# A change to a kernel

A Trainium2 kernel in raw Bass. Each change is traced through the code before it is run; then its result is given, and at the end why.

## The inputs

From the reference program:

~~~python
kernel_name = 'mk_seq_postln_d1_jaxref_r4_7b5d95'
~~~

The reference program's inputs, by name, type and shape:

~~~text
L0_attn_x: float32 [32, 512, 256]
L0_attn_norm1_g: float32 [256]
L0_attn_norm1_b: float32 [256]
L0_attn_in_proj_w: float32 [1024, 256]
L0_attn_conv_w: float32 [512, 1, 4]
L0_attn_conv_b: float32 [512]
L0_attn_x_proj_w: float32 [48, 512]
L0_attn_dt_proj_w: float32 [512, 16]
L0_attn_dt_proj_b: float32 [512]
L0_attn_A_log: float32 [512, 16]
L0_attn_D_param: float32 [512]
L0_attn_out_proj_w: float32 [256, 512]
L0_attn_norm2_g: float32 [256]
L0_attn_norm2_b: float32 [256]
L0_attn_mlp_w1: float32 [512, 256]
L0_attn_mlp_b1: float32 [512]
L0_attn_mlp_w2: float32 [256, 512]
L0_attn_mlp_b2: float32 [256]
L0_ffn_gate_w: float32 [8, 256]
L0_ffn_wg: float32 [8, 128, 256]
L0_ffn_wu: float32 [8, 128, 256]
L0_ffn_wd: float32 [8, 256, 128]
L0_ffn_sg: float32 [128, 256]
L0_ffn_su: float32 [128, 256]
L0_ffn_sd: float32 [256, 128]
~~~

## The kernel

This version passes the check below. Parts that the changes do not touch are left out, as marked.

~~~python
import numpy as np
import concourse.bass as bass
from concourse import mybir
from contextlib import ExitStack
TICKS = 64
def group_sizes(n):
    sizes = []
    for size in (1, 1, 2, 4):
        if n > size:
            sizes.append(size)
            n -= size
    while n:
        sizes.append(min(6, n))
        n -= sizes[-1]
    return sizes[::-1]
AT = {
    "ACT_experts": [125.8349, 126.2786, 128.6914, 129.7322, 133.1345, 133.8168, 136.4565, 138.5684, 141.2255,
        141.2472, 144.8707, 145.174, 146.9989, 148.4336, 152.7768, 154.8916, 157.6147, 160.6303, 161.7127, 162.675,
        167.7438, 168.8768, 173.6123, 175.3521],
    "ACT_finish": [152.1132, 152.6474, 152.6474, 152.8346, 154.7691, 154.7881, 154.9777, 155.2449, 156.499, 156.6221,
        156.6221, 156.6963, 167.925, 168.5433, 169.0152, 169.4621, 169.7055, 169.7055, 170.3904, 170.668, 171.6446,
        171.7721, 173.8009, 174.6068, 192.2694, 194.3961, 194.7513, 196.7923, 197.6055, 199.4175, 199.7463, 200.386,
# ... lines 23 to 120 left out
def build(nc, a, out):
    F32, BF16 = mybir.dt.float32, mybir.dt.bfloat16
    ALU = mybir.AluOpType
    ACT = mybir.ActivationFunctionType
    AX = mybir.AxisListType
    P = 128
    NB, T, D = a["x"].shape
    DI = a["conv_w"].shape[1] * P
    NS = a["A_log"].shape[2]
    NK = a["conv_w"].shape[2]
    NE = a["gate_w"].shape[2]
    NTB, KD, CT = T // P, D // P, DI // P
    R = a["dt_proj_w"].shape[0]
    NX = R + 2 * NS
    E0 = 64
    EPS = 1e-5
    HALF = T // 2
    CH, NBB = 1, 4
    NCH = NS // CH
    STEPS = NS * CT
    NX_IN = 3
    NHB = 9
    OPENED, NACC = (0, NS // 2, NS - 1), 3
    NO = len(OPENED)
    ROW = D + 1
    WIDE = KD * 2 * P + D
    groups = group_sizes(NB)
    NG = len(groups)
# ... lines 149 to 152 left out
    NT = max(tiles)
    CAP = max(groups) * T
    ROOM = CAP + P
    ROWS = NE * ROOM + 28 * P
    NKEPT = 16
    OFF = [groups[g - 2] * T + P if g >= NG - 2 else 0 for g in range(NG)]
    before = [g - 4 if g >= NG - 2 else g - 2 for g in range(NG)]
    pairs_to = [sum(tiles[:g + 1]) // 2 for g in range(NG)]
    PERIODS, PAIRS_MAX, FINS_MAX, NR = NB + 3, 12, 3, 3
# ... lines 162 to 169 left out
        done = min(ready - finished, 1 if b < NB - 9 else 2 if b < NB - 5 else 3)
# ... lines 171 to 177 left out
    with ctx:
        def sb(name, shape, dtype=F32):
            return ctx.enter_context(nc.sbuf_tensor(name, shape, dtype))
        def sem(name):
            return ctx.enter_context(nc.semaphore("s_" + name))
# ... lines 183 to 195 left out
        A = sb("A", [P, CT, NS])
# ... lines 197 to 199 left out
        rank = sb("rank", [P, NTB, NE])
# ... lines 201 to 210 left out
        xs = sb("xs", [P, NTB, ROW])
# ... lines 212 to 218 left out
        squared = sb("squared", [P, D])
        ve = {k: sb(f"ve_{k}", [P, NTB]) for k in ("pre", "mid", "post", "fin")}
        m_half = sb("m_half", [P, NTB])
        rs = {k: sb(f"rs_{k}", [P, NTB]) for k in ("pre", "mid", "post", "fin")}
        nb = {k: sb(f"nb_{k}", [P, NTB]) for k in ("pre", "mid", "post", "fin")}
        mx, sm, top2 = [sb(f"r1_{i}", [P, NTB]) for i in range(3)]
        one1, one2, weight = [sb(f"r8_{i}", [P, NTB, NE]) for i in range(3)]
        ones16, before16 = sb("ones16", [P, P], BF16), sb("before16", [P, P], BF16)
        chosen, prefix = sb("chosen", [P, NTB, NE], BF16), sb("prefix", [P, NTB + 1, NE], BF16)
        slot = sb("slot", [P, 2, NTB])
        slots = sb("slots", [P, NKEPT, 2, NTB], mybir.dt.uint32)
        count, bases = sb("count", [P, NE]), {o: sb(f"base{o}", [P, NE]) for o in sorted(set(OFF))}
        few = sb("few", [P, DI + T])
        M0, B2 = 64, 96
        M_DT = 64
# ... lines 234 to 245 left out
        xsT, ge = sb("xsT", [P, T]), sb("ge", [P, HALF])
        xin = [sb(f"xin{i}", [P, 2, ROW]) for i in range(NR)]
        wx = [sb(f"wx{i}", [P, 2, WIDE]) for i in range(2)]
        fx = sb("fx", [P, NTB, D])
        ps = [ctx.enter_context(nc.psum_tensor(f"ps{i}", [P, 512], F32)) for i in range(8)]
        psA, psH, psP, psE, psG = ps[0:2], ps[2:4], ps[4], ps[5], ps[6:8]
        pr, eq, key, rest, pos = [psG[1][:, P + i * NTB * NE:P + (i + 1) * NTB * NE].rearrange(
            "p (t e) -> p t e", e=NE) for i in range(5)]
        key1, key2 = [psG[1][:, 3 * P + i * NTB:3 * P + (i + 1) * NTB] for i in range(2)]
        B_scratch = nc.dram_tensor("B_scratch", (NB, NS * T), F32, kind="Internal").ap()
        X_slots = [nc.dram_tensor(f"X_slots{i}", (ROWS, ROW), F32, kind="Internal").ap() for i in range(2)]
        Y_slots = [nc.dram_tensor(f"Y_slots{i}", (ROWS, D), F32, kind="Internal").ap() for i in range(2)]
        zeros = nc.dram_tensor("zeros", (P, 2 * ROW), F32, kind="Internal").ap()
        shared = nc.dram_tensor("shared", (NB, P, NTB * D), F32, kind="Internal").ap()
        tok_pre = [dtx[i][:, 0:2, :].rearrange("p a (t d) -> p (a t) d", d=D) for i in range(2)]
# ... lines 261 to 266 left out
        def halves(v):
            v = v[:].rearrange("p a d -> p (a d)")
            return [v[:, i * T * CT // 2:i * T * CT // 2 + WIDE] for i in range(2)]
# ... lines 270 to 272 left out
        def to_finish(f):
            if f >= NB - 2:
                return xt[f % NX_IN]
            return acc[f % 2][:, :, 0:D] if f >= NB - 4 else fx
# ... lines 277 to 286 left out
        s_zeroed, s_consts, s_halved, s_A_exp = sem("zeroed"), sem("consts"), sem("halved"), sem("A_exp")
# ... lines 288 to 297 left out
        s_route, s_silu_s, s_hidden_s = sem("route"), sem("silu_s"), sem("hidden_s")
# ... lines 299 to 305 left out
        s_route_exp, s_tanh_s, s_xsT, s_tanh_e, s_yo = [sem(n) for n in ("route_exp", "tanh_s", "xsT", "tanh_e", "yo")]
# ... lines 307 to 311 left out
        s_h_turned, s_z_mm, s_y_turned, s_out_mm = sem("h_turned"), sem("z_mm"), sem("y_turned"), sem("out_mm")
        s_m1_mm, s_m2_mm, s_gate_mm, s_rank_mm = sem("m1_mm"), sem("m2_mm"), sem("gate_mm"), sem("rank_mm")
        s_up_s, s_down_s, s_xs_turned, s_up_e, s_down_e = [sem(n) for n in ("up_s", "down_s", "xs_turned", "up_e",
                                                                            "down_e")]
        s_up_d, s_tanh_d, s_silu_d, s_hidden_d = [sem(n + "_d") for n in ("up", "tanh", "silu", "hidden")]
        s_down_d, s_summed, s_var_last = sem("down_d"), sem("summed"), sem("var_last")
        NROUTE, NMETA = 21, 18
        loads = [(norm1, "norm1"), (w_in, "in_proj_w"), (conv_w, "conv_w"), (conv_b, "conv_b"), (w_x, "x_proj_w"),
                 (w_dt, "dt_proj_w"), (dt_b, "dt_proj_b"), (A, "A_log"), (D_col, "D_param"), (w_out, "out_proj_w"),
                 (norm2, "norm2"), (w_m1, "mlp_w1"), (b1, "mlp_b1"), (w_m2, "mlp_w2"), (w_gate, "gate_w")]
        NFIRST = 9
        FIRST_WEIGHTS, ALL_WEIGHTS = 16 * NFIRST, 16 * (len(loads) - NFIRST + 2)
        CONSTS = 8 + (1 + len(bases)) * NE + CAP // P + NT
        CLEARS = ROWS // P // 2
        def per_batch(b, j, n):
            return b * n + j + 1
        def scans(b, n, j):
            return (b * NS + n) * CT + j + 1
        def weighs(b, n, t):
            k = sum(o <= n for o in OPENED)
            if n in OPENED:
                return s_weighed0, (b * NO + k - 1) * NTB + t + 1
            return s_weighed, (b * (NS - NO) + n - k) * NTB + t + 1
        def sums(b, n, t):
            if n == NS - 1:
                return dt[b % 2][:, t, :]
            return acc[(b * 2 + sum(o <= n for o in OPENED) - 1) % NACC][:, t, :]
        def gathers(b):
            return 2 * 16 * (b + 1)
        def stores(p, k):
            return 32 * ((p - k) // NR + 1)
        def bank(b, j):
            return psP if b else (psP, psE, psG[0], psG[1])[j]
        def empty(b, n):
            for _ in range(n):
                yield b
        block = ctx.enter_context(nc.Block())
        @block.sync
        def _(sp):
            def rows(b):
                sp.dma_start(xt[b % NX_IN][:], a["x"][b].rearrange("(t p) d -> p t d", p=P)).then_inc(
                    s_x_in[b % NX_IN], 16)
# ... lines 354 to 362 left out
            def inputs():
                for b in range(1, NB):
                    yield b
                    if b >= NX_IN:
                        sp.wait_ge(s_kept, (b - NX_IN + 1) * 16)
                    rows(b)
            def behind():
                yield 0
                sp.wait_ge(s_consts, CONSTS)
                sp.dma_start(zeros, xin[0][:].rearrange("p a d -> p (a d)")).then_inc(s_zeros, 16)
                for i in range(2):
                    yield 0
                    sp.dma_start(X_slots[i][NE * ROOM:ROWS, :].rearrange("(p a) d -> p a d", p=P), xin[0][:, 0, :].rearrange(
                        "p (o d) -> p o d", o=1).broadcast_to([P, (ROWS - NE * ROOM) // P, ROW])).then_inc(s_behind, 16)
            def clear():
                for i in range(2):
                    rows = Y_slots[i].rearrange("(p n a) d -> p n (a d)", p=P, a=2)
                    for k in range(CLEARS):
                        yield first[i] + groups[i] * k // CLEARS
                        if (i, k) == (0, 0):
                            sp.wait_ge(s_zeros, 16)
                        sp.dma_start(rows[:, k, :], zeros[:, 0:2 * D]).then_inc(s_Y_cleared[i], 16)
            def B_rows():
                for b in range(NB):
                    yield b
                    sp.wait_ge(s_dbc, b + 1)
                    sp.dma_start(B_scratch[b].rearrange("(n t) -> n t", t=T), dbc[R:R + NS, :]).then_inc(s_B_out, 16)
            def B_spread():
                for g in range(NB * NCH):
                    b, ch = divmod(g, NCH)
                    yield b
                    if g >= NBB:
                        sp.wait_ge(s_dBx, (g - NBB + 1) * CH * 2)
                    sp.wait_ge(s_B_out, 16 * (b + 1))
                    sp.dma_start(Bbc[g % NBB][:].rearrange("p n t -> p (n t)"),
                                 B_scratch[b:b + 1, ch * CH * T:(ch + 1) * CH * T].broadcast_to([P, CH * T])).then_inc(
                        s_B_in[g % NBB], 16)
            def pad(g):
                sp.wait_ge(s_meta, (g + 1) * NMETA)
                if g < 2:
                    sp.wait_ge(s_Y_cleared[g], CLEARS * 16)
                    sp.wait_ge(s_zeros, 16)
                    sp.wait_ge(s_behind, 32)
                for e in range(NE):
                    r = sp.value_load(ends[g % 2][0:1, e:e + 1], min_val=0, max_val=ROWS - P)
                    sp.dma_start(X_slots[g % 2][bass.ds(r, P), :], zeros[:, 0:ROW]).then_inc(s_padded[g % 2], 16)
            def all_rows(g):
                sp.wait_ge(s_scattered, (first[g] + groups[g]) * 2 * NTB * 16)
                sp.wait_ge(s_padded[g % 2], (g // 2 + 1) * NE * 16)
            def last():
                for e in range(NE):
                    yield NB - 1
                    if e == 0:
                        sp.wait_ge(s_scan, (NB - 1) * STEPS)
                        sp.wait_ge(s_out_mm, (NB - 1) * 2)
                        sp.wait_ge(s_kept, (NB - 2) * 16)
                    sp.dma_start(w_dense[e], a["experts"][e]).then_inc(s_w_dense, 16)
# ... lines 420 to 479 left out
        def _(pool):
            pool.memset(ident[:], 0.0).then_inc(s_zeroed, 1)
            pool.memset(before16[:], 1.0).then_inc(s_zeroed, 1)
            pool.memset(m_half[:], -0.5).then_inc(s_consts, 1)
            pool.memset(ones16[:], 1.0).then_inc(s_consts, 1)
            pool.memset(xin[0][:], 0.0).then_inc(s_consts, 1)
            pool.memset(prefix[:, 0, :], 0.0).then_inc(s_consts, 1)
            for e in range(NE):
                pool.memset(rank[:, :, e:e + 1], float(NE - e)).then_inc(s_consts, 1)
                for o in bases:
                    pool.memset(bases[o][:, e:e + 1], float(e * ROOM + o)).then_inc(s_consts, 1)
            pool.wait_ge(s_zeroed, 2)
            pool.affine_select(out=ident[:], in_=ident[:], compare_op=ALU.not_equal, fill=1.0, base=0,
                               pattern=[[-1, P]], channel_multiplier=1).then_inc(s_consts, 1)
            pool.affine_select(out=before16[:], in_=before16[:], compare_op=ALU.is_ge, fill=0.0, base=-1,
                               pattern=[[1, P]], channel_multiplier=-1).then_inc(s_consts, 1)
            pool.wait_ge(s_consts, CONSTS)
            def normed(k, n, s_var, s_rstd, s_norm, b):
                pool.wait_ge(s_total[k], (n + 1) * NTB)
                pool.tensor_scalar(less[k][:], total[k][:], -1.0 / D, None, ALU.mult).then_inc(s_less[k], 1)
                yield b
                pool.wait_ge(s_squares[k], (n + 1) * NTB)
                if n:
                    pool.wait_ge(s_norm, n * NTB)
                pool.tensor_scalar(ve[k][:], squares[k][:], 1.0 / D, EPS, ALU.mult, ALU.add).then_inc(s_var, 1)
                pool.wait_ge(s_var, n + 1)
                pool.tensor_tensor(rs[k][:], ve[k][:], m_half[:], ALU.pow).then_inc(s_rstd, 1)
                pool.wait_ge(s_rstd, n * 2 + 1)
                pool.tensor_tensor(nb[k][:], less[k][:], rs[k][:], ALU.mult).then_inc(s_rstd, 1)
            def pre():
                for b in range(NB):
                    yield b
                    yield from normed("pre", b, s_var_pre, s_rstd_pre, s_norm_pre, b)
                    for h, j0 in enumerate(range(0, CT, 2)):
# ... lines 514 to 517 left out
                        pool.tensor_tensor(dt[b % 2][:, two, :], dt[b % 2][:, two, :],
                                           dtx[b % 2][:, two, :], ALU.add).then_inc(s_dt_sum, 1)
                        pool.wait_ge(s_dt_sum, per_batch(b, h, 2))
                        pool.wait_ge(s_silu_x, b + 1)
                        pool.tensor_tensor(dtx[b % 2][:, two, :], dt[b % 2][:, two, :], xc[b % 2][:, two, :],
                                           ALU.mult).then_inc(s_dtx, 1)
            def scan():
                for u in range(NB * NS * 2):
                    b, n, h = u // (2 * NS), u // 2 % NS, u % 2
                    g = b * NCH + n // CH
                    yield b
                    pool.wait_ge(s_B_in[g % NBB], (g // NBB + 1) * 16)
                    pool.wait_ge(s_dtx, per_batch(b, h, 2))
                    if u >= 3:
                        pool.wait_ge(s_scan, (u - 2) * 2)
                    pool.tensor_tensor(dBx[u % 3][:], dtx[b % 2][:, 2 * h:2 * h + 2, :],
                                       Bbc[g % NBB][:, n % CH:n % CH + 1, :].broadcast_to([P, 2, T]),
                                       ALU.mult).then_inc(s_dBx, 1)
            def post():
                for b in range(NB):
# ... lines 538 to 541 left out
                    if b:
                        pool.wait_ge(s_norm_post, b * NTB)
                    pool.tensor_scalar(ve["post"][:], mv[:, :, 1], EPS, None, ALU.add).then_inc(s_var_post, 1)
                    pool.tensor_scalar(nb["post"][:], mv[:, :, 0], -1.0, None, ALU.mult).then_inc(s_var_post, 1)
                    pool.wait_ge(s_var_post, (b + 1) * 2)
# ... lines 547 to 552 left out
                    for c in range(2):
                        if c:
                            yield b
                            pool.wait_ge(s_scattered, (b * 2 + 1) * NTB * 16)
                            pool.tensor_scalar(xs[:, :, D], top2[:], 1.0, None, ALU.mult).then_inc(s_second, 1)
                        for t in range(NTB):
                            yield b
# ... lines 560 to 608 left out
        def _(act):
# ... lines 610 to 612 left out
            def square(k, n, src, b, s_var, spare):
                for t in range(NTB):
                    yield b
                    if t == 0:
                        act.wait_ge(s_less[k], n + 1)
                        if n:
                            act.wait_ge(s_var, n)
                    if k == "fin" and t:
                        act.wait_ge(s_squares[k], n * NTB + t)
                    act.activation(spare(t), src(t), ACT.Square, bias=less[k][:, t:t + 1],
                                   accum_out=squares[k][:, t:t + 1]).then_inc(s_squares[k], 1)
            def pre():
                for b in range(NB):
# ... lines 626 to 679 left out
                    act.wait_ge(s_dt_abs, (b + 1) * CT)
                    act.activation(dtx[s2][:], dtx[s2][:], ACT.Exp, scale=-1.0).then_inc(s_dt_exp, 1)
                    act.wait_ge(s_dt_exp, b + 1)
                    act.activation(dtx[s2][:], dtx[s2][:], ACT.Ln, bias=1.0).then_inc(s_dt_ln, 1)
            def scan():
                for s in range(NB * STEPS):
                    b, n, j = s // STEPS, s // CT % NS, s % CT
                    yield b
                    if s >= 2:
                        act.wait_ge(s_scan, s - 1)
                    act.wait_ge(s_dt_sum, per_batch(b, j // 2, 2))
                    act.activation(psA[s % 2][:], dt[b % 2][:, j, :], ACT.Exp, scale=A[:, j, n:n + 1]).then_inc(s_dA, 1)
            def weigh():
                for b in range(NB):
# ... lines 694 to 704 left out
            def post():
                for b in range(NB):
# ... lines 707 to 749 left out
                                       scale=rs["post"][:, t:t + 1], bias=nb["post"][:, t:t + 1]).then_inc(s_norm_post, 1)
                    for k in range(KD):
                        yield b
                        act.wait_ge(s_x2_turned, per_batch(b, k, KD))
                        act.activation(mT[:, k, :], psG[k][:], ACT.Copy).then_inc(s_x2T, 1)
                    yield b
                    act.wait_ge(s_route, b * NROUTE + 2)
                    act.activation(pr, pr, ACT.Exp).then_inc(s_route_exp, 1)
                    for q in range(2):
                        yield b
                        act.wait_ge(s_up_s, per_batch(b, q, 2))
                        act.activation(gs[q], psG[0][:, 0:HALF], ACT.Tanh, scale=0.5).then_inc(s_tanh_s, 1)
                        yield b
                        act.wait_ge(s_down_s, per_batch(b, q, 2))
# ... lines 764 to 787 left out
            def results():
                for b in range(PERIODS):
                    for p in pairs_in[b]:
                        if p is None:
                            yield from empty(b, 2)
                            continue
                        for i in range(2):
                            yield b
                            act.wait_ge(s_down_e, p + 1)
                            act.activation(xin[p % NR][:, i, 0:D], psE[:, i * D:(i + 1) * D], ACT.Copy,
                                           scale=xin[p % NR][:, i, D:ROW]).then_inc(s_yo, 1)
            def last():
                for e in range(NE):
                    yield NB - 1
                    act.wait_ge(s_up_d, e + 1)
                    act.activation(hs[e][:], ps_up[e % 2][0][:], ACT.Tanh, scale=0.5).then_inc(s_tanh_d, 1)
# ... lines 804 to 834 left out
        def _(pe):
            pe.wait_ge(s_first, FIRST_WEIGHTS)
            pe.wait_ge(s_consts, CONSTS)
            def pre():
                for b in range(NB):
# ... lines 840 to 883 left out
            def turn():
                for w in range(NB * NS * NTB):
                    n, t = divmod(w, NTB)
                    yield w // (NS * NTB)
                    if w >= 2:
                        pe.wait_ge(*weighs((w - 2) // (NS * NTB), (w - 2) // NTB % NS, (w - 2) % NTB))
                    pe.wait_ge(s_scan, n * CT + CT)
                    for j in range(CT):
                        i = pe.transpose(psH[w % 2][:, j * P:(j + 1) * P],
                                         hs[(n * CT + j) % NHB][:, t * P:(t + 1) * P], ident[:])
                    i.then_inc(s_h_turned, 1)
            def post():
                for b in range(NB):
# ... lines 897 to 991 left out
                    for q in range(2):
# ... lines 993 to 998 left out
                                              stop=(k == KD - 1))
                        i.then_inc(s_up_s, 1)
                        if q == 0 and b == NB - 1:
                            yield from empty(b, 1)
                        elif q == 0:
                            yield b
                            pe.wait_ge(s_route, (b + 1) * NROUTE)
                            pe.matmul(psG[1][:, 64:64 + (NTB + 1) * NE], ones16[:], prefix[:].rearrange("p t e -> p (t e)"),
                                      start=True, stop=False, skip_group_check=True)
                            pe.matmul(psG[1][:, 64:64 + NTB * NE], before16[:], chosen[:].rearrange("p t e -> p (t e)"),
                                      start=False, stop=True, skip_group_check=True).then_inc(s_rank_mm, 1)
                        yield b
                        pe.wait_ge(s_hidden_s, per_batch(b, q, 2))
                        if (b, q) == (0, 0):
                            pe.wait_ge(s_halved, 1)
                        for t in range(2):
                            pe.matmul(psG[0][:, t * D:(t + 1) * D], gs[q][:, t * P:(t + 1) * P], ws_d, start=True, stop=False,
# ... lines 1016 to 1057 left out
            def results():
                for b in range(PERIODS):
                    for p in pairs_in[b]:
                        if p is None:
                            yield from empty(b, 1)
                            continue
                        yield b
                        pe.wait_ge(s_hidden_e, p + 1)
                        for m in range(2):
                            i = pe.matmul(psE[:, m * D:(m + 1) * D], ge[:, m * P:(m + 1) * P],
                                          wx[p % 2][:, m, KD * 2 * P:WIDE], start=True, stop=True)
                        i.then_inc(s_down_e, 1)
# ... lines 1070 to 1104 left out
        def _(dve):
# ... lines 1106 to 1110 left out
            for k in range(NT):
                dve.memset(tile_no[:, k:k + 1], float(k)).then_inc(s_consts, 1)
            dve.wait_ge(s_first, FIRST_WEIGHTS)
            dve.wait_ge(s_A_exp, 1)
            dve.tensor_scalar(A[:], A[:], -1.0, None, ALU.mult).then_inc(s_negated, 1)
            dve.wait_ge(s_consts, CONSTS)
            for j in range(CT):
                dve.tensor_scalar(D_diag[:, j, :], ident[:], D_col[:, j:j + 1], None, ALU.mult).then_inc(s_diag, 1)
            def pre():
                for b in range(NB):
                    c = xc[b % 2]
                    for j in range(CT):
                        for s in range(1, NK):
# ... lines 1124 to 1128 left out
                            dve.scalar_tensor_tensor(out=c[:, j, s:], in0=bank(b, j)[:, 0:T - s],
                                                     scalar=conv_w[:, j, NK - 1 - s:NK - s], in1=c[:, j, s:],
                                                     op0=ALU.mult, op1=ALU.add).then_inc(s_tap, 1)
            def scan():
                for s in range(NB * STEPS):
                    yield s // STEPS
                    dve.wait_ge(s_dA, s + 1)
                    dve.wait_ge(s_dBx, s // 2 + 1)
                    if s >= NHB:
                        dve.wait_ge(s_h_turned, ((s - NHB) // CT + 1) * NTB)
                    dve.tensor_tensor_scan(hs[s % NHB][:], psA[s % 2][:], dBx[s // 2 % 3][:, s % 2, :], 0.0,
                                           ALU.mult, ALU.add).then_inc(s_scan, 1)
            def weigh():
                for b in range(NB):
                    for n in range(NS):
                        if n in OPENED:
                            continue
                        for t in range(NTB):
# ... lines 1147 to 1153 left out
                            dve.scalar_tensor_tensor(out=o, in0=psH[w % 2][:], scalar=C_tok[b % 2][:, t, n:n + 1],
                                                     in1=o, op0=ALU.mult, op1=ALU.add).then_inc(s_weighed, 1)
            def norm(b):
                for t in range(NTB):
                    yield b
                    if t % 2 == 0:
                        dve.wait_ge(s_m2_mm, per_batch(b, t // 2, 2))
                    if t == 0 and b:
                        dve.wait_ge(s_norm_post, b * NTB)
                    dve.bn_stats(stats[:, t, :], psG[t // 2][:, t % 2 * D:(t % 2 + 1) * D]).then_inc(s_bn_post, 1)
                yield b
                dve.wait_ge(s_bn_post, (b + 1) * NTB)
                for t in range(NTB):
                    dve.bn_aggr(mv[:, t, :], stats[:, t, :]).then_inc(s_mean_post, 1)
            def hidden(b, q):
                yield b
                if (b, q) == (0, 0):
                    dve.wait_ge(s_weights, ALL_WEIGHTS)
                    dve.tensor_scalar(ws_d, ws_d, 0.5, None, ALU.mult).then_inc(s_halved, 1)
                dve.wait_ge(s_tanh_s, per_batch(b, q, 2))
                dve.scalar_tensor_tensor(out=gs[q], in0=gs[q], scalar=1.0, in1=psG[0][:, 0:HALF], op0=ALU.add,
                                         op1=ALU.mult).then_inc(s_silu_s, 1)
                dve.wait_ge(s_silu_s, per_batch(b, q, 2))
                dve.tensor_tensor(gs[q], gs[q], psG[0][:, HALF:T], ALU.mult).then_inc(s_hidden_s, 1)
            def post():
                def wide(v):
                    return v.rearrange("p (t o) -> p t o", o=1).broadcast_to([P, NTB, NE])
                for b in range(NB):
# ... lines 1182 to 1184 left out
                        dve.wait_ge(s_y_turned, per_batch(b, j, CT))
                        dve.wait_ge(s_silu_z, b + 1)
                        dve.tensor_tensor(c[:, j, :], psG[j % 2][:], post_tmp[:, j, :], ALU.mult).then_inc(s_gated, 1)
                    yield from norm(b)
                    done = b * NROUTE
                    lg = psG[1][:, 0:NTB * NE].rearrange("p (t e) -> p t e", e=NE)
                    rk = psG[1][:, 64:64 + NTB * NE].rearrange("p (t e) -> p t e", e=NE)
                    top1 = xs[:, :, D:ROW].rearrange("p t o -> p (t o)")
                    yield b
                    dve.wait_ge(s_gate_mm, b + 1)
                    dve.tensor_reduce(mx[:], lg, AX.X, ALU.max).then_inc(s_route, 1)
                    dve.wait_ge(s_route, done + 1)
                    dve.tensor_tensor(pr, lg, wide(mx[:]), ALU.subtract).then_inc(s_route, 1)
                    yield b
                    dve.wait_ge(s_route_exp, b + 1)
                    dve.tensor_reduce(sm[:], pr, AX.X, ALU.add).then_inc(s_route, 1)
                    dve.wait_ge(s_route, done + 3)
                    dve.reciprocal(sm[:], sm[:]).then_inc(s_route, 1)
                    dve.wait_ge(s_route, done + 4)
                    yield b
                    dve.scalar_tensor_tensor(out=pr, in0=pr, scalar=0.5, in1=wide(sm[:]), op0=ALU.mult,
                                             op1=ALU.mult).then_inc(s_route, 1)
                    dve.wait_ge(s_route, done + 5)
                    if b:
                        dve.wait_ge(s_scattered, b * 2 * NTB * 16)
                    dve.tensor_reduce(top1, pr, AX.X, ALU.max).then_inc(s_route, 1)
                    dve.wait_ge(s_route, done + 6)
                    dve.tensor_tensor(eq, pr, xs[:, :, D:ROW].broadcast_to([P, NTB, NE]), ALU.is_equal).then_inc(s_route, 1)
                    dve.wait_ge(s_route, done + 7)
                    yield b
                    dve.tensor_tensor(key, eq, rank[:], ALU.mult).then_inc(s_route, 1)
                    dve.wait_ge(s_route, done + 8)
                    dve.tensor_reduce(key1, key, AX.X, ALU.max).then_inc(s_route, 1)
                    dve.wait_ge(s_route, done + 9)
                    dve.tensor_tensor(one1[:], rank[:], wide(key1), ALU.is_equal).then_inc(s_route, 1)
                    dve.wait_ge(s_route, done + 10)
                    yield b
                    dve.scalar_tensor_tensor(out=rest, in0=one1[:], scalar=-2.0, in1=pr, op0=ALU.mult,
                                             op1=ALU.add).then_inc(s_route, 1)
                    dve.wait_ge(s_route, done + 11)
                    dve.tensor_reduce(top2[:], rest, AX.X, ALU.max).then_inc(s_route, 1)
                    dve.wait_ge(s_route, done + 12)
                    dve.tensor_tensor(eq, rest, wide(top2[:]), ALU.is_equal).then_inc(s_route, 1)
                    dve.wait_ge(s_route, done + 13)
                    yield b
                    dve.tensor_tensor(key, eq, rank[:], ALU.mult).then_inc(s_route, 1)
                    dve.wait_ge(s_route, done + 14)
                    dve.tensor_reduce(key2, key, AX.X, ALU.max).then_inc(s_route, 1)
                    dve.wait_ge(s_route, done + 15)
                    dve.tensor_tensor(one2[:], rank[:], wide(key2), ALU.is_equal).then_inc(s_route, 1)
                    dve.wait_ge(s_route, done + 16)
                    if b == NB - 1:
                        yield b
                        dve.tensor_tensor(key, one1[:], xs[:, :, D:ROW].broadcast_to([P, NTB, NE]), ALU.mult).then_inc(
                            s_combined, 1)
                        dve.tensor_tensor(weight[:], one2[:], wide(top2[:]), ALU.mult).then_inc(s_combined, 1)
                        dve.wait_ge(s_combined, 2)
                        dve.tensor_tensor(weight[:], key, weight[:], ALU.add).then_inc(s_combined, 1)
                        yield from hidden(b, 0)
                        yield from empty(b, 2)
                        yield from hidden(b, 1)
                        continue
                    yield b
                    dve.tensor_tensor(chosen[:], one1[:], one2[:], ALU.add).then_inc(s_route, 1)
                    for t in range(NTB):
                        dve.wait_ge(s_route, done + 17 + t)
                        dve.tensor_tensor(prefix[:, t + 1, :], prefix[:, t, :], chosen[:, t, :], ALU.add).then_inc(
                            s_route, 1)
                    yield from hidden(b, 0)
                    g, start = group[b], b == first[group[b]]
                    yield b
                    dve.wait_ge(s_rank_mm, b + 1)
                    if b:
                        dve.wait_ge(s_count, b)
                    counts = bases[OFF[g]] if start else count
                    dve.tensor_tensor(pos, rk, counts[:].rearrange("p (o e) -> p o e", o=1).broadcast_to([P, NTB, NE]),
                                      ALU.add).then_inc(s_slot_at, 1)
                    dve.wait_ge(s_slot_at, b * 5 + 1)
                    dve.tensor_tensor(count[:], psG[1][:, 64 + NTB * NE:64 + (NTB + 1) * NE], counts[:], ALU.add).then_inc(
                        s_count, 1)
                    dve.tensor_tensor(key, pos, one1[:], ALU.mult).then_inc(s_slot_at, 1)
                    dve.wait_ge(s_slot_at, b * 5 + 2)
                    dve.tensor_tensor(eq, pos, one2[:], ALU.mult).then_inc(s_slot_at, 1)
                    yield b
                    dve.tensor_reduce(slot[:, 0, :], key, AX.X, ALU.add).then_inc(s_slot_at, 1)
                    dve.wait_ge(s_slot_at, b * 5 + 3)
                    dve.tensor_reduce(slot[:, 1, :], eq, AX.X, ALU.add).then_inc(s_slot_at, 1)
                    dve.wait_ge(s_slot_at, b * 5 + 5)
                    dve.tensor_scalar(slots[:, b % NKEPT, :, :], slot[:], 1.0, None, ALU.mult).then_inc(s_slot, 2)
                    yield from hidden(b, 1)
            def experts():
                for b in range(PERIODS):
                    for p in pairs_in[b]:
                        if p is None:
                            yield from empty(b, 1)
                            continue
                        yield b
                        dve.wait_ge(s_tanh_e, p + 1)
                        dve.scalar_tensor_tensor(out=ge[:], in0=ge[:], scalar=1.0, in1=psE[:, 0:HALF], op0=ALU.add,
                                                 op1=ALU.mult).then_inc(s_silu_e, 1)
                        dve.wait_ge(s_silu_e, p + 1)
                        dve.tensor_tensor(ge[:], ge[:], psE[:, HALF:T], ALU.mult).then_inc(s_hidden_e, 1)
            def last():
                for s in range(NE + 1):
# ... lines 1289 to 1296 left out
                    if s:
# ... lines 1298 to 1303 left out
                        for t in range(NTB):
                            if e:
                                dve.wait_ge(s_summed, (e - 1) * NTB + t + 1)
                            dve.scalar_tensor_tensor(out=y_dense[:, t, :], in0=ps_down[e % 2][t // 2][:, t % 2 * D:(t % 2 + 1) * D],
                                                     scalar=weight[:, t, e:e + 1], in1=y_dense[:, t, :], op0=ALU.mult,
                                                     op1=ALU.add).then_inc(s_summed, 1)
                for t in range(NTB):
                    dve.wait_ge(s_summed, (NE - 1) * NTB + t + 1)
# ... lines 1312 to 1317 left out
            def meta():
                for g in range(NG - 1):
                    yield from group_tiles(g, first[g] + groups[g] - 1)
            def group_tiles(g, b):
                done, w = g * NMETA, where[g % 2]
                def by_expert(v):
                    return v.rearrange("p (o e) -> p o e", o=1).broadcast_to([1, NT, NE])
# ... lines 1325 to 1330 left out
                dve.tensor_scalar(ends[g % 2], count[M0:M0 + 1, :], 1.0, None, ALU.mult).then_inc(s_meta, 1)
                dve.tensor_tensor(cum0, count[M0:M0 + 1, :], bases[OFF[g]][M0:M0 + 1, :], ALU.subtract).then_inc(s_meta, 1)
                dve.wait_ge(s_meta, done + 2)
                dve.tensor_tensor(over, cum0.rearrange("p (e o) -> p e o", o=1).broadcast_to([1, NE, CAP // P]),
# ... lines 1335 to 1363 left out
def lay_out(i):
    def tiles(w):
        k, m = w.shape
        return w.reshape(k // 128, 128, m).transpose(1, 0, 2)
    def cols(v):
        return v.reshape(-1, 128).T
    g = {k: np.asarray(v) for k, v in i.items()}
    L = lambda k: g["L0_attn_" + k]
    E = lambda k: g["L0_ffn_" + k]
# ... lines 1373 to 1384 left out
def kernel(**inputs):
    import concourse.bacc as bacc
    from concourse.bass_utils import run_bass_kernel_spmd
    nc = bacc.Bacc("TRN2", target_bir_lowering=False, num_devices=1)
    arrays, aps = {}, {}
    for name, v in lay_out(inputs).items():
        v = np.ascontiguousarray(v)
        arrays[f"in_{name}"] = v
        aps[name] = nc.dram_tensor(f"in_{name}", v.shape, mybir.dt.from_np(v.dtype), kind="ExternalInput").ap()
    out = nc.dram_tensor("out", aps["x"].shape, mybir.dt.float32, kind="ExternalOutput").ap()
    build(nc, aps, out)
    return run_bass_kernel_spmd(nc, [arrays], core_ids=[0]).results[0]["out"]
~~~

## The check

Each version is built for the chip and then run in the instruction-level simulator with its race detector on. The run must end, and the outputs must be finite and agree with the reference within bounds. A version can fail by a data race, a semaphore race, a deadlock, NaN or inf, wrong values, a read of memory that it has not written, or a refusal by the build. The simulator fills memory that was never written with NaN and refuses most reads of bytes that still belong to an earlier tile.

## Change 1, to the kernel above

~~~diff
--- before.py
+++ after.py
@@ -222,9 +222,10 @@
         rs = {k: sb(f"rs_{k}", [P, NTB]) for k in ("pre", "mid", "post", "fin")}
         nb = {k: sb(f"nb_{k}", [P, NTB]) for k in ("pre", "mid", "post", "fin")}
         mx, sm, top2 = [sb(f"r1_{i}", [P, NTB]) for i in range(3)]
-        one1, one2, weight = [sb(f"r8_{i}", [P, NTB, NE]) for i in range(3)]
+        one1, one2, rest = [sb(f"r8_{i}", [P, NTB, NE]) for i in range(3)]
+        weight = rest
         ones16, before16 = sb("ones16", [P, P], BF16), sb("before16", [P, P], BF16)
-        chosen, prefix = sb("chosen", [P, NTB, NE], BF16), sb("prefix", [P, NTB + 1, NE], BF16)
+        chosen = sb("chosen", [P, NTB + 1, NE], BF16)
         slot = sb("slot", [P, 2, NTB])
         slots = sb("slots", [P, NKEPT, 2, NTB], mybir.dt.uint32)
         count, bases = sb("count", [P, NE]), {o: sb(f"base{o}", [P, NE]) for o in sorted(set(OFF))}
@@ -249,9 +250,11 @@
         fx = sb("fx", [P, NTB, D])
         ps = [ctx.enter_context(nc.psum_tensor(f"ps{i}", [P, 512], F32)) for i in range(8)]
         psA, psH, psP, psE, psG = ps[0:2], ps[2:4], ps[4], ps[5], ps[6:8]
-        pr, eq, key, rest, pos = [psG[1][:, P + i * NTB * NE:P + (i + 1) * NTB * NE].rearrange(
-            "p (t e) -> p t e", e=NE) for i in range(5)]
-        key1, key2 = [psG[1][:, 3 * P + i * NTB:3 * P + (i + 1) * NTB] for i in range(2)]
+        eq, key, pos = [psG[1][:, P + i * NTB * NE:P + (i + 1) * NTB * NE].rearrange(
+            "p (t e) -> p t e", e=NE) for i in range(3)]
+        less1, less2, key1, key2 = [psG[1][:, 2 * P + i:2 * P + j] for i, j in (
+            (0, NTB * NE), (NTB * NE, NTB * NE + NTB), (64, 64 + NTB), (72, 72 + NTB))]
+        both, pr = [psG[1][:, i * P:i * P + NTB * NE + NTB] for i in (2, 3)]
         B_scratch = nc.dram_tensor("B_scratch", (NB, NS * T), F32, kind="Internal").ap()
         X_slots = [nc.dram_tensor(f"X_slots{i}", (ROWS, ROW), F32, kind="Internal").ap() for i in range(2)]
         Y_slots = [nc.dram_tensor(f"Y_slots{i}", (ROWS, D), F32, kind="Internal").ap() for i in range(2)]
@@ -315,7 +318,7 @@
                                                                             "down_e")]
         s_up_d, s_tanh_d, s_silu_d, s_hidden_d = [sem(n + "_d") for n in ("up", "tanh", "silu", "hidden")]
         s_down_d, s_summed, s_var_last = sem("down_d"), sem("summed"), sem("var_last")
-        NROUTE, NMETA = 21, 18
+        NROUTE, NCHOSEN, NMETA = 16, 12, 18
         loads = [(norm1, "norm1"), (w_in, "in_proj_w"), (conv_w, "conv_w"), (conv_b, "conv_b"), (w_x, "x_proj_w"),
                  (w_dt, "dt_proj_w"), (dt_b, "dt_proj_b"), (A, "A_log"), (D_col, "D_param"), (w_out, "out_proj_w"),
                  (norm2, "norm2"), (w_m1, "mlp_w1"), (b1, "mlp_b1"), (w_m2, "mlp_w2"), (w_gate, "gate_w")]
@@ -483,7 +486,7 @@
             pool.memset(m_half[:], -0.5).then_inc(s_consts, 1)
             pool.memset(ones16[:], 1.0).then_inc(s_consts, 1)
             pool.memset(xin[0][:], 0.0).then_inc(s_consts, 1)
-            pool.memset(prefix[:, 0, :], 0.0).then_inc(s_consts, 1)
+            pool.memset(chosen[:, 0, :], 0.0).then_inc(s_consts, 1)
             for e in range(NE):
                 pool.memset(rank[:, :, e:e + 1], float(NE - e)).then_inc(s_consts, 1)
                 for o in bases:
@@ -753,8 +756,8 @@
                         act.wait_ge(s_x2_turned, per_batch(b, k, KD))
                         act.activation(mT[:, k, :], psG[k][:], ACT.Copy).then_inc(s_x2T, 1)
                     yield b
-                    act.wait_ge(s_route, b * NROUTE + 2)
-                    act.activation(pr, pr, ACT.Exp).then_inc(s_route_exp, 1)
+                    act.wait_ge(s_route, b * NROUTE + 7)
+                    act.activation(pr, both, ACT.Exp).then_inc(s_route_exp, 1)
                     for q in range(2):
                         yield b
                         act.wait_ge(s_up_s, per_batch(b, q, 2))
@@ -1002,11 +1005,14 @@
                             yield from empty(b, 1)
                         elif q == 0:
                             yield b
-                            pe.wait_ge(s_route, (b + 1) * NROUTE)
-                            pe.matmul(psG[1][:, 64:64 + (NTB + 1) * NE], ones16[:], prefix[:].rearrange("p t e -> p (t e)"),
-                                      start=True, stop=False, skip_group_check=True)
-                            pe.matmul(psG[1][:, 64:64 + NTB * NE], before16[:], chosen[:].rearrange("p t e -> p (t e)"),
-                                      start=False, stop=True, skip_group_check=True).then_inc(s_rank_mm, 1)
+                            pe.wait_ge(s_route, b * NROUTE + NCHOSEN)
+                            for n in range(NTB):
+                                pe.matmul(psG[1][:, 64 + n * NE:64 + (NTB + 1) * NE], ones16[:],
+                                          chosen[:, 0:NTB + 1 - n, :].rearrange("p t e -> p (t e)"), start=(n == 0),
+                                          stop=False, skip_group_check=True)
+                            pe.matmul(psG[1][:, 64:64 + NTB * NE], before16[:],
+                                      chosen[:, 1:NTB + 1, :].rearrange("p t e -> p (t e)"), start=False, stop=True,
+                                      skip_group_check=True).then_inc(s_rank_mm, 1)
                         yield b
                         pe.wait_ge(s_hidden_s, per_batch(b, q, 2))
                         if (b, q) == (0, 0):
@@ -1188,53 +1194,54 @@
                     yield from norm(b)
                     done = b * NROUTE
                     lg = psG[1][:, 0:NTB * NE].rearrange("p (t e) -> p t e", e=NE)
+                    lm = less1.rearrange("p (t e) -> p t e", e=NE)
                     rk = psG[1][:, 64:64 + NTB * NE].rearrange("p (t e) -> p t e", e=NE)
                     top1 = xs[:, :, D:ROW].rearrange("p t o -> p (t o)")
                     yield b
                     dve.wait_ge(s_gate_mm, b + 1)
                     dve.tensor_reduce(mx[:], lg, AX.X, ALU.max).then_inc(s_route, 1)
                     dve.wait_ge(s_route, done + 1)
-                    dve.tensor_tensor(pr, lg, wide(mx[:]), ALU.subtract).then_inc(s_route, 1)
+                    dve.tensor_tensor(lm, lg, wide(mx[:]), ALU.subtract).then_inc(s_route, 1)
+                    dve.wait_ge(s_route, done + 2)
+                    yield b
+                    dve.scalar_tensor_tensor(out=key, in0=lm, scalar=0.0, in1=rank[:], op0=ALU.is_equal,
+                                             op1=ALU.mult).then_inc(s_route, 1)
+                    dve.wait_ge(s_route, done + 3)
+                    dve.tensor_reduce(key1, key, AX.X, ALU.max).then_inc(s_route, 1)
+                    dve.wait_ge(s_route, done + 4)
+                    dve.tensor_tensor(one1[:], rank[:], wide(key1), ALU.is_equal).then_inc(s_route, 1)
+                    dve.wait_ge(s_route, done + 5)
+                    yield b
+                    dve.scalar_tensor_tensor(out=rest[:], in0=one1[:], scalar=-1e30, in1=lm, op0=ALU.mult,
+                                             op1=ALU.add).then_inc(s_route, 1)
+                    dve.wait_ge(s_route, done + 6)
+                    dve.tensor_reduce(less2, rest[:], AX.X, ALU.max).then_inc(s_route, 1)
+                    dve.wait_ge(s_route, done + 7)
+                    dve.tensor_tensor(eq, rest[:], wide(less2), ALU.is_equal).then_inc(s_route, 1)
+                    dve.wait_ge(s_route, done + 8)
+                    yield b
+                    dve.tensor_tensor(key, eq, rank[:], ALU.mult).then_inc(s_route, 1)
+                    dve.wait_ge(s_route, done + 9)
+                    dve.tensor_reduce(key2, key, AX.X, ALU.max).then_inc(s_route, 1)
+                    dve.wait_ge(s_route, done + 10)
+                    dve.tensor_tensor(one2[:], rank[:], wide(key2), ALU.is_equal).then_inc(s_route, 1)
+                    dve.wait_ge(s_route, done + 11)
+                    yield b
+                    dve.tensor_tensor(chosen[:, 1:NTB + 1, :], one1[:], one2[:], ALU.add).then_inc(s_route, 1)
                     yield b
                     dve.wait_ge(s_route_exp, b + 1)
-                    dve.tensor_reduce(sm[:], pr, AX.X, ALU.add).then_inc(s_route, 1)
-                    dve.wait_ge(s_route, done + 3)
+                    dve.tensor_reduce(sm[:], pr[:, 0:NTB * NE].rearrange("p (t e) -> p t e", e=NE), AX.X, ALU.add).then_inc(s_route, 1)
+                    dve.wait_ge(s_route, done + 13)
                     dve.reciprocal(sm[:], sm[:]).then_inc(s_route, 1)
-                    dve.wait_ge(s_route, done + 4)
-                    yield b
-                    dve.scalar_tensor_tensor(out=pr, in0=pr, scalar=0.5, in1=wide(sm[:]), op0=ALU.mult,
-                                             op1=ALU.mult).then_inc(s_route, 1)
-                    dve.wait_ge(s_route, done + 5)
+                    dve.wait_ge(s_route, done + 14)
                     if b:
                         dve.wait_ge(s_scattered, b * 2 * NTB * 16)
-                    dve.tensor_reduce(top1, pr, AX.X, ALU.max).then_inc(s_route, 1)
-                    dve.wait_ge(s_route, done + 6)
-                    dve.tensor_tensor(eq, pr, xs[:, :, D:ROW].broadcast_to([P, NTB, NE]), ALU.is_equal).then_inc(s_route, 1)
-                    dve.wait_ge(s_route, done + 7)
-                    yield b
-                    dve.tensor_tensor(key, eq, rank[:], ALU.mult).then_inc(s_route, 1)
-                    dve.wait_ge(s_route, done + 8)
-                    dve.tensor_reduce(key1, key, AX.X, ALU.max).then_inc(s_route, 1)
-                    dve.wait_ge(s_route, done + 9)
-                    dve.tensor_tensor(one1[:], rank[:], wide(key1), ALU.is_equal).then_inc(s_route, 1)
-                    dve.wait_ge(s_route, done + 10)
-                    yield b
-                    dve.scalar_tensor_tensor(out=rest, in0=one1[:], scalar=-2.0, in1=pr, op0=ALU.mult,
-                                             op1=ALU.add).then_inc(s_route, 1)
-                    dve.wait_ge(s_route, done + 11)
-                    dve.tensor_reduce(top2[:], rest, AX.X, ALU.max).then_inc(s_route, 1)
-                    dve.wait_ge(s_route, done + 12)
-                    dve.tensor_tensor(eq, rest, wide(top2[:]), ALU.is_equal).then_inc(s_route, 1)
-                    dve.wait_ge(s_route, done + 13)
-                    yield b
-                    dve.tensor_tensor(key, eq, rank[:], ALU.mult).then_inc(s_route, 1)
-                    dve.wait_ge(s_route, done + 14)
-                    dve.tensor_reduce(key2, key, AX.X, ALU.max).then_inc(s_route, 1)
+                    dve.tensor_scalar(top1, sm[:], 0.5, None, ALU.mult).then_inc(s_route, 1)
                     dve.wait_ge(s_route, done + 15)
-                    dve.tensor_tensor(one2[:], rank[:], wide(key2), ALU.is_equal).then_inc(s_route, 1)
-                    dve.wait_ge(s_route, done + 16)
+                    dve.tensor_tensor(top2[:], pr[:, NTB * NE:NTB * NE + NTB], top1, ALU.mult).then_inc(s_route, 1)
                     if b == NB - 1:
                         yield b
+                        dve.wait_ge(s_route, done + 16)
                         dve.tensor_tensor(key, one1[:], xs[:, :, D:ROW].broadcast_to([P, NTB, NE]), ALU.mult).then_inc(
                             s_combined, 1)
                         dve.tensor_tensor(weight[:], one2[:], wide(top2[:]), ALU.mult).then_inc(s_combined, 1)
@@ -1244,12 +1251,6 @@
                         yield from empty(b, 2)
                         yield from hidden(b, 1)
                         continue
-                    yield b
-                    dve.tensor_tensor(chosen[:], one1[:], one2[:], ALU.add).then_inc(s_route, 1)
-                    for t in range(NTB):
-                        dve.wait_ge(s_route, done + 17 + t)
-                        dve.tensor_tensor(prefix[:, t + 1, :], prefix[:, t, :], chosen[:, t, :], ALU.add).then_inc(
-                            s_route, 1)
                     yield from hidden(b, 0)
                     g, start = group[b], b == first[group[b]]
                     yield b
~~~

### Trace

1. The diff, in order.
- Allocations: `rest` becomes an SBUF tensor, `weight = rest` aliases it, `prefix` goes, and `chosen` grows to `[P, NTB + 1, NE]` in BF16.
- PSUM views in `psG[1]`: `eq, key, pos` move; `less1, less2, key1, key2, both, pr` are placed anew.
- Counts: `NROUTE` goes from 21 to 16, and `NCHOSEN` is 12.
- Pool: the memset now targets `chosen[:, 0, :]`.
- ACT: Exp waits for `b * NROUTE + 7`, reads `both` and writes `pr`.
- PE: the rank product becomes NTB matmuls with `ones16` plus one with `before16`, after a wait for 12.
- DVE: the routing works on logits; the exponential is consumed late. The prefix loop is removed.

2. Sizes. `x` has the shape `[32, 512, 256]`, so T = 512 and NTB = 4. The column 64 + 5·NE and the name `r8_` fit NE = 8. Then `eq` is at 128..160, `key` at 160..192, `pos` at 192..224, `less1` at 256..288, `less2` at 288..292, `key1` at 320..324, `key2` at 328..332, and `pr` at 384..420. `both` is 256..292, exactly `less1` plus `less2`. The rank product uses 64..104 and the logits 0..32. Nothing overlaps by bytes.

3. Is each operand legal? The Trainium skill (PSUM page) allows one PSUM tensor input per VectorE instruction. The first `key` takes `lm` from PSUM and `rank` from SBUF. `rest` takes `one1` from SBUF and `lm`. `eq` takes `rest[:]` from SBUF and `less2` from PSUM. `top2` takes `pr` and the SBUF `top1`. The `lm` subtraction takes `lg` and the SBUF `mx`. All PSUM writes are fp32. Every form is legal.

4. Is the arithmetic right? The maximum entry of `lm` is 0, so `is_equal` 0 times `rank` selects the first maximum through `key1`. `rest` puts -1e30 on it, and `less2` is the second logit less the first. Exp gives e2 and the terms of the sum. `top1` = 0.5/sum, and `top2` = e2·0.5/sum. These match the old weights, and -1e30 times 0 is finite.

5. Rank product. For n = 0 the output is 64..104 with `chosen[:, 0:5]`; for n = 1 it is 72..104 with `chosen[:, 0:4]`; for n = 3 it is 88..104 with `chosen[:, 0:2]`. Block m receives chosen rows m, m-1, ..., with row 0 zero. Block 4 gets rows 4, 3, 2, 1: the total. Block 0 gets zero. Only n = 0 has `start`, and it covers all 40 columns, so later matmuls add. The values equal the old prefix.

6. Who writes `chosen` before PE reads it? Row 0 comes from Pool, counted once in `CONSTS`, which PE waits for. Rows 1..4 come from DVE increment 12. For batch b + 1 the rewrite follows `dve.wait_ge(s_rank_mm, b + 1)` in batch b. Ordered.

7. Count of `s_route`: lg's maximum 1, subtraction 2, key 3, key1 4, one1 5, rest 6, less2 7, eq 8, key 9, key2 10, one2 11, chosen 12, sm 13, reciprocal 14, top1 15, top2 16. This agrees with 16 per batch: batch 1 starts at 16. Could increment 13 meet PE's wait for 12? Both come from DVE, a strict FIFO engine, so 12 stands first.

8. Is `top2` settled before Pool copies it? Its increment 16 is not waited for in an ordinary batch, but later DVE instructions, up to `s_slot`, follow it on the same queue. Pool's first wait in `post` is left out. The last batch waits for `done + 16`. The overwrite in batch b follows the `s_scattered` wait, so earlier readers are done.

9. Cycle of waits? DVE stops at `s_route_exp` after increment 12; ACT needs only 7 and PE only 12. Neither depends on something DVE issues afterwards within this block. No cycle closes here, though placement by `weave` is left out.

10. Yields per batch of the routing part: formerly 7, then hidden 1, rank and reduce 2, hidden 1, making 11; the last batch had 7 + 1 + 2 + 1 = 11. Now an ordinary batch has 6 + 1 + 2 + 1 = 10, the last 11. The `AT` lists do not change in the diff. What `weave` does with a missing slot is left out, so this remains only a risk.

11. ACT against DVE in `psG[1]`. Formerly, after increment 2, DVE's next access to the bank stood behind `dve.wait_ge(s_route_exp, b + 1)`. Now increment 7 releases ACT, which reads 256..292 and writes 384..420. The same increment releases `dve.tensor_tensor(eq, rest[:], wide(less2), ...)`, which reads 288..292 and writes 128..160. Then `key`, `key2` and `one2` also touch the bank. Does anything separate Exp from these? The wait for `s_route_exp` now comes after increment 12. ACT waits only for 7. Hence at b = 0, and in every batch, Exp and increment 8 are unordered in one bank and all quadrants. The byte sets are disjoint or read-only together, but the PSUM page of the Trainium skill states that ScalarE and VectorE in one bank and quadrant collide, even at disjoint columns and even read against read.

12. PE against the others. PE's wait is now 12 instead of the whole batch. The rank matmuls write 64..104 of `psG[1]`, while DVE's `sm` reduce and `top2` read `pr` at 384..420 in the same bank. Neither `s_route_exp` nor increments 13 to 16 appear in PE's wait. DVE's later wait for `s_rank_mm` comes after those reads, so it cannot order them. This is a second unordered pair of the same kind.

13. Weighing. Values, counts and byte-level order hold. The faults are the bank overlaps: Exp beside `eq`, then the rank matmuls beside the reads of `pr`. Both are permitted in every batch, and the first pair is released by the very same increment. The slot mismatch is less certain. The forecast is a PSUM bank conflict, with the reservation that disjoint bytes may escape if the two never overlap in the simulated time.

Verdict before the run: it fails with a data race (chance of passing: 36 in 100).

### Result

The version failed with a data race.

~~~text
PsumBankConflict: PSUM bank conflict (core 0): Activation READ(ps7) and the earlier DVE WRITE(ps7) both use PSUM bank 7, partitions 0-31, and nothing orders them: the earlier instruction is DVE instruction #323 and engine Activation is only synchronized with DVE instructions through #322.
Prior Instruction I-61857 : DVE TensorTensor wait:S[s_route]>=7 out=[dt.float32@ps7_set+128:[[512, 128], [1, 32]]] in=[dt.float32@r8_2_set:[[32, 128], [1, 32]], dt.float32@ps7_set+288:[[512, 128], [1, 4], [0, 8]]] op=AluOpType.is_equal  update:S[s_route]++1
Current Instruction I-24586 : ACT Activation wait:S[s_route]>=7 out=[dt.float32@ps7_set+384:[[512, 128], [1, 36]]] in=[dt.float32@ps7_set+256:[[512, 128], [1, 36]], 0, 1, 0] func=ActivationFunctionType.Exp  update:S[s_route_exp]++1
~~~

## Trying a fix

Step 11 found the reported pair: DVE's `eq` writes `ps7` at 128 while ACT's Exp reads it at 256, both after `s_route` 7. Step 12 names its twin, the rank matmuls beside the reads of `pr`. DVE must wait for Exp before `eq`, and PE for all of `NROUTE`. The slot missing in step 10 is restored too.

~~~diff
--- before.py
+++ after.py
@@ -319,5 +319,5 @@
         s_up_d, s_tanh_d, s_silu_d, s_hidden_d = [sem(n + "_d") for n in ("up", "tanh", "silu", "hidden")]
         s_down_d, s_summed, s_var_last = sem("down_d"), sem("summed"), sem("var_last")
-        NROUTE, NCHOSEN, NMETA = 16, 12, 18
+        NROUTE, NMETA = 16, 18
         loads = [(norm1, "norm1"), (w_in, "in_proj_w"), (conv_w, "conv_w"), (conv_b, "conv_b"), (w_x, "x_proj_w"),
                  (w_dt, "dt_proj_w"), (dt_b, "dt_proj_b"), (A, "A_log"), (D_col, "D_param"), (w_out, "out_proj_w"),
@@ -1006,5 +1006,5 @@
                         elif q == 0:
                             yield b
-                            pe.wait_ge(s_route, b * NROUTE + NCHOSEN)
+                            pe.wait_ge(s_route, (b + 1) * NROUTE)
                             for n in range(NTB):
                                 pe.matmul(psG[1][:, 64 + n * NE:64 + (NTB + 1) * NE], ones16[:],
@@ -1218,4 +1218,5 @@
                     dve.tensor_reduce(less2, rest[:], AX.X, ALU.max).then_inc(s_route, 1)
                     dve.wait_ge(s_route, done + 7)
+                    dve.wait_ge(s_route_exp, b + 1)
                     dve.tensor_tensor(eq, rest[:], wide(less2), ALU.is_equal).then_inc(s_route, 1)
                     dve.wait_ge(s_route, done + 8)
@@ -1230,5 +1231,4 @@
                     dve.tensor_tensor(chosen[:, 1:NTB + 1, :], one1[:], one2[:], ALU.add).then_inc(s_route, 1)
                     yield b
-                    dve.wait_ge(s_route_exp, b + 1)
                     dve.tensor_reduce(sm[:], pr[:, 0:NTB * NE].rearrange("p (t e) -> p t e", e=NE), AX.X, ALU.add).then_inc(s_route, 1)
                     dve.wait_ge(s_route, done + 13)
@@ -1252,4 +1252,5 @@
                         yield from hidden(b, 1)
                         continue
+                    yield b
                     yield from hidden(b, 0)
                     g, start = group[b], b == first[group[b]]
~~~

Exp starts after increment 7, and DVE touches `psG[1]` again only after `s_route_exp`. PE enters the bank after increment 16, behind every read of `pr`. The extra yield gives ordinary batches their former 11 slots, so `hidden` and the rank wait likely keep their places. The remaining risk is a deadlock through the interleaving that is left out: ACT now holds at Exp for increment 7 instead of 2. The run reached Exp once, which speaks against it. Chance of passing: 77 in 100.

The patched version passed the check.

The run confirms that both bank pairs are ordered and that the interleaving, partly left out, does not deadlock; nothing was run on a chip. The patch cures the fault. It gives up Exp beside increment 8 and the rank matmuls' start at 12. The added `yield b` rests on the left-out `weave`; no run shows it was needed.

## Why change 1 failed

The deciding rule is in the message (one bank, nothing orders them) and on the Trainium skill's PSUM page: ScalarE and VectorE accesses to one bank and quadrant at the same time collide even at disjoint columns, raising `PSUM_COLLISION`, mostly with wrong reads or dropped writes. Before the change, DVE's next routing access after increment 2 stood behind `s_route_exp`. Results on a chip can be harmed, since one increment releases both instructions; not run.

The trace in hindsight. The forecast was right, and step 11 decided it. Step 13's reservation, "disjoint bytes may escape if the two never overlap", is false for this check: the message objects to missing order, although the columns are disjoint. Step 13's "Both are permitted in every batch" is also false for the second pair: in the last batch PE takes `yield from empty(b, 1)` and issues no rank matmuls, so only the first pair occurs there. Step 12's second fault follows from the printed waits but is not named by the message, and PE's lines before the rank matmuls and the interleaving are partly left out, so no run shows it; the patched version orders this pair by the wait for `(b + 1) * NROUTE`. Step 10's doubt rested on the left-out `weave`. The patched version restores the slot in the same run. Step 8 partly rested on left-out `post` lines.

To carry over. When a wait on another engine is moved later, or its count is lowered, so that work overlaps, list every PSUM access that can now run beside the other engine's, by bank and quadrant rather than by column.
